# Routed-expert stage: the eight-block pipeline carried across turn boundaries on the tensor, scalar and vector engines, and the slot-row loads moved to the sync queue

A Trainium2 kernel in raw Bass, reviewed for correctness before it was run.

## The reference

~~~python
import numpy as np
import jax
import jax.numpy as jnp
def _softmax(x, axis=-1):
    return jax.nn.softmax(x, axis=axis)
def _gelu(x):
    return jax.nn.gelu(x, approximate=True)
def _silu(x):
    return jax.nn.silu(x)
def _sigmoid(x):
    return jax.nn.sigmoid(x)
def _layernorm(x, axis=-1, eps=1e-05):
    m = jnp.mean(x, axis=axis, keepdims=True)
    v = jnp.var(x, axis=axis, keepdims=True)
    return (x - m) / jnp.sqrt(v + eps)
def _scatter_add(tgt, idx, src, axis=0):
    return tgt.at[idx].add(src)
def _segment_sum(src, seg, n):
    return jax.ops.segment_sum(src, seg, n)
kernel_name = 'mk_prb_d2_jaxref_r4_63808b'
def setup_inputs(seed: int=0):
    np.random.seed(seed)
    _w = jnp.asarray
    def _L0_attn_setup():
        import jax, jax.numpy as jnp
        import numpy as np
        LN_EPS = 1e-05
        key = jax.random.key(seed)
        k_u, k_B, k_C = jax.random.split(key, 3)
        Bsz, L, d_model, d_state = (8, 1024, 256, 64)
        u = jax.random.normal(k_u, (Bsz, L, d_model), dtype=jnp.float32)
        log_neg_real = -0.5 * jnp.ones((d_state,), jnp.float32)
        imag = jnp.arange(1, d_state + 1, dtype=jnp.float32)
        B_mat = jax.random.normal(k_B, (d_state, d_model), jnp.float32) / d_model ** 0.5
        C_mat = jax.random.normal(k_C, (d_model, d_state), jnp.float32) / d_state ** 0.5
        D = jnp.zeros((d_model,), jnp.float32)
        gamma = jnp.ones((d_model,), jnp.float32)
        beta = jnp.zeros((d_model,), jnp.float32)
        return {'u': u, 'log_neg_real': log_neg_real, 'imag': imag, 'B_mat': B_mat, 'C_mat': C_mat, 'D': D, 'gamma': gamma, 'beta': beta}
    _L0_attn_in = _L0_attn_setup()
    def _L0_ffn_setup():
        import jax, jax.numpy as jnp
        import numpy as np
        from jax import lax
        HIDDEN = 256
        INTER = 128
        E = 64
        K = 6
        G = 8
        TG = 4
        NSH = 2
        ISH = INTER * NSH
        def _moe_forward(hidden_states, gate_w, gate_bias, eg_w, eu_w, ed_w, sg_w, su_w, sd_w):
            B, S, H = hidden_states.shape
            x = hidden_states.reshape(-1, H)
            T = x.shape[0]
            shared = jax.nn.silu(x @ sg_w.T) * (x @ su_w.T) @ sd_w.T
            logits = x @ gate_w.T
            scores = jax.nn.sigmoid(logits) + gate_bias
            group_scores = scores.reshape(T, G, E // G).max(axis=-1)
            _, sel_groups = lax.top_k(group_scores, TG)
            group_mask = jnp.zeros((T, G), scores.dtype).at[jnp.arange(T)[:, None], sel_groups].set(1.0)
            mask = jnp.repeat(group_mask, E // G, axis=1)
            masked_scores = scores * mask
            topk_w, topk_i = lax.top_k(masked_scores, K)
            topk_w = topk_w / (topk_w.sum(axis=-1, keepdims=True) + 1e-08)
            comb = jnp.zeros((T, E), x.dtype).at[jnp.arange(T)[:, None], topk_i].add(topk_w)
            h = jax.nn.silu(jnp.einsum('th,eih->eti', x, eg_w)) * jnp.einsum('th,eih->eti', x, eu_w)
            routed = jnp.einsum('eti,ehi,te->th', h, ed_w, comb)
            return (shared + routed).reshape(B, S, H)
        key = jax.random.key(seed)
        ks = jax.random.split(key, 9)
        s = 0.02
        return {'hidden_states': jax.random.normal(ks[0], (1, 256, HIDDEN), jnp.float32), 'gate_w': jax.random.normal(ks[1], (E, HIDDEN), jnp.float32) * s, 'gate_bias': jnp.zeros((E,), jnp.float32), 'eg_w': jax.random.normal(ks[2], (E, INTER, HIDDEN), jnp.float32) * s, 'eu_w': jax.random.normal(ks[3], (E, INTER, HIDDEN), jnp.float32) * s, 'ed_w': jax.random.normal(ks[4], (E, HIDDEN, INTER), jnp.float32) * s, 'sg_w': jax.random.normal(ks[5], (ISH, HIDDEN), jnp.float32) * s, 'su_w': jax.random.normal(ks[6], (ISH, HIDDEN), jnp.float32) * s, 'sd_w': jax.random.normal(ks[7], (HIDDEN, ISH), jnp.float32) * s}
    _L0_ffn_in = _L0_ffn_setup()
    def _L1_attn_setup():
        import jax, jax.numpy as jnp
        import numpy as np
        B, S, D = (4, 512, 256)
        H, C = (16, 64)
        HID = H * C
        key = jax.random.key(seed)
        ks = jax.random.split(key, 9)
        scale = 0.02
        return {'x': jax.random.normal(ks[0], (B, S, D), dtype=jnp.float32), 'Wq': jax.random.normal(ks[1], (D, HID), dtype=jnp.float32) * scale, 'bq': jnp.zeros((HID,), dtype=jnp.float32), 'Wk': jax.random.normal(ks[2], (D, HID), dtype=jnp.float32) * scale, 'bk': jnp.zeros((HID,), dtype=jnp.float32), 'Wv': jax.random.normal(ks[3], (D, HID), dtype=jnp.float32) * scale, 'bv': jnp.zeros((HID,), dtype=jnp.float32), 'Wo': jax.random.normal(ks[4], (HID, D), dtype=jnp.float32) * scale, 'bo': jnp.zeros((D,), dtype=jnp.float32)}
    _L1_attn_in = _L1_attn_setup()
    def _L1_ffn_setup():
        import jax, jax.numpy as jnp
        import numpy as np
        DIM = 256
        HIDDEN = 768
        SCALE = 1.0 / 127.0
        def _dequant(w_int, dtype):
            return w_int.astype(dtype) * jnp.asarray(SCALE, dtype)
        key = jax.random.key(seed)
        k_x, k_g, k_u, k_d = jax.random.split(key, 4)
        x = jax.random.normal(k_x, (4, 512, DIM), dtype=jnp.float32)
        w_gate = jax.random.randint(k_g, (HIDDEN, DIM), -127, 128, dtype=jnp.int32)
        w_up = jax.random.randint(k_u, (HIDDEN, DIM), -127, 128, dtype=jnp.int32)
        w_down = jax.random.randint(k_d, (DIM, HIDDEN), -127, 128, dtype=jnp.int32)
        return {'x': x, 'w_gate': w_gate, 'w_up': w_up, 'w_down': w_down}
    _L1_ffn_in = _L1_ffn_setup()
    _d = {'L0_attn_u': _L0_attn_in['u'], 'L0_attn_log_neg_real': _L0_attn_in['log_neg_real'], 'L0_attn_imag': _L0_attn_in['imag'], 'L0_attn_B_mat': _L0_attn_in['B_mat'], 'L0_attn_C_mat': _L0_attn_in['C_mat'], 'L0_attn_D': _L0_attn_in['D'], 'L0_attn_gamma': _L0_attn_in['gamma'], 'L0_attn_beta': _L0_attn_in['beta'], 'L0_ffn_gate_w': _L0_ffn_in['gate_w'], 'L0_ffn_gate_bias': _L0_ffn_in['gate_bias'], 'L0_ffn_eg_w': _L0_ffn_in['eg_w'], 'L0_ffn_eu_w': _L0_ffn_in['eu_w'], 'L0_ffn_ed_w': _L0_ffn_in['ed_w'], 'L0_ffn_sg_w': _L0_ffn_in['sg_w'], 'L0_ffn_su_w': _L0_ffn_in['su_w'], 'L0_ffn_sd_w': _L0_ffn_in['sd_w'], 'L1_attn_Wq': _L1_attn_in['Wq'], 'L1_attn_bq': _L1_attn_in['bq'], 'L1_attn_Wk': _L1_attn_in['Wk'], 'L1_attn_bk': _L1_attn_in['bk'], 'L1_attn_Wv': _L1_attn_in['Wv'], 'L1_attn_bv': _L1_attn_in['bv'], 'L1_attn_Wo': _L1_attn_in['Wo'], 'L1_attn_bo': _L1_attn_in['bo'], 'L1_ffn_w_gate': _L1_ffn_in['w_gate'], 'L1_ffn_w_up': _L1_ffn_in['w_up'], 'L1_ffn_w_down': _L1_ffn_in['w_down']}
    _x0 = _d['L0_attn_u']
    _d['L0_attn_u'] = jax.random.normal(jax.random.fold_in(jax.random.key(seed), 1), (4, 1024, 256), dtype=_x0.dtype)
    del _x0
    return _d
def reference(L0_attn_u, L0_attn_log_neg_real, L0_attn_imag, L0_attn_B_mat, L0_attn_C_mat, L0_attn_D, L0_attn_gamma, L0_attn_beta, L0_ffn_gate_w, L0_ffn_gate_bias, L0_ffn_eg_w, L0_ffn_eu_w, L0_ffn_ed_w, L0_ffn_sg_w, L0_ffn_su_w, L0_ffn_sd_w, L1_attn_Wq, L1_attn_bq, L1_attn_Wk, L1_attn_bk, L1_attn_Wv, L1_attn_bv, L1_attn_Wo, L1_attn_bo, L1_ffn_w_gate, L1_ffn_w_up, L1_ffn_w_down):
    def _L0_attn_ref(u, log_neg_real, imag, B_mat, C_mat, D, gamma, beta):
        import jax, jax.numpy as jnp
        import numpy as np
        LN_EPS = 1e-05
        Bsz, L, d_model = u.shape
        d_state = log_neg_real.shape[0]
        a = jax.lax.complex(-jnp.exp(log_neg_real), imag)
        a_bar = jnp.exp(a)
        b_bar = ((a_bar - 1.0) / a)[:, None] * B_mat.astype(a.dtype)
        Bu = jnp.einsum('bld,nd->bln', u.astype(a.dtype), b_bar)
        def step(h, x_t):
            h = h * a_bar + x_t
            return (h, h)
        h0 = jnp.zeros((Bsz, d_state), a.dtype)
        _, hs = jax.lax.scan(step, h0, jnp.swapaxes(Bu, 0, 1))
        hs = jnp.swapaxes(hs, 0, 1)
        y = jnp.einsum('bln,dn->bld', hs, C_mat.astype(a.dtype)).real + D * u
        x = u + y
        mu = jnp.mean(x, axis=-1, keepdims=True)
        var = jnp.mean((x - mu) ** 2, axis=-1, keepdims=True)
        return (x - mu) * jax.lax.rsqrt(var + LN_EPS) * gamma + beta
    def _L0_ffn_ref(hidden_states, gate_w, gate_bias, eg_w, eu_w, ed_w, sg_w, su_w, sd_w):
        import jax, jax.numpy as jnp
        import numpy as np
        from jax import lax
        HIDDEN = 256
        INTER = 128
        E = 64
        K = 6
        G = 8
        TG = 4
        NSH = 2
        ISH = INTER * NSH
        def _moe_forward(hidden_states, gate_w, gate_bias, eg_w, eu_w, ed_w, sg_w, su_w, sd_w):
            B, S, H = hidden_states.shape
            x = hidden_states.reshape(-1, H)
            T = x.shape[0]
            shared = jax.nn.silu(x @ sg_w.T) * (x @ su_w.T) @ sd_w.T
            logits = x @ gate_w.T
            scores = jax.nn.sigmoid(logits) + gate_bias
            group_scores = scores.reshape(T, G, E // G).max(axis=-1)
            _, sel_groups = lax.top_k(group_scores, TG)
            group_mask = jnp.zeros((T, G), scores.dtype).at[jnp.arange(T)[:, None], sel_groups].set(1.0)
            mask = jnp.repeat(group_mask, E // G, axis=1)
            masked_scores = scores * mask
            topk_w, topk_i = lax.top_k(masked_scores, K)
            topk_w = topk_w / (topk_w.sum(axis=-1, keepdims=True) + 1e-08)
            comb = jnp.zeros((T, E), x.dtype).at[jnp.arange(T)[:, None], topk_i].add(topk_w)
            h = jax.nn.silu(jnp.einsum('th,eih->eti', x, eg_w)) * jnp.einsum('th,eih->eti', x, eu_w)
            routed = jnp.einsum('eti,ehi,te->th', h, ed_w, comb)
            return (shared + routed).reshape(B, S, H)
        return _moe_forward(hidden_states, gate_w, gate_bias, eg_w, eu_w, ed_w, sg_w, su_w, sd_w)
    def _L1_attn_ref(x, Wq, bq, Wk, bk, Wv, bv, Wo, bo):
        import jax, jax.numpy as jnp
        import numpy as np
        B, S, D = (4, 512, 256)
        H, C = (16, 64)
        HID = H * C
        b, s, _ = x.shape
        inv_sqrt_c = jnp.asarray(1.0 / C ** 0.5, dtype=x.dtype)
        Q = (x @ Wq + bq).reshape(b, s, H, C) * inv_sqrt_c
        K = (x @ Wk + bk).reshape(b, s, H, C)
        V = (x @ Wv + bv).reshape(b, s, H, C)
        scores = jnp.einsum('bshq,bshk->bshqk', Q, K)
        mask = jnp.triu(jnp.ones((C, C), dtype=bool), 1)
        scores = jnp.where(mask, jnp.asarray(-jnp.inf, scores.dtype), scores)
        w = jax.nn.softmax(scores, axis=-1)
        attn = jnp.einsum('bshqk,bshk->bshq', w, V)
        attn = attn.reshape(b, s, HID)
        return attn @ Wo + bo
    def _L1_ffn_ref(x, w_gate, w_up, w_down):
        import jax, jax.numpy as jnp
        import numpy as np
        DIM = 256
        HIDDEN = 768
        SCALE = 1.0 / 127.0
        def _dequant(w_int, dtype):
            return w_int.astype(dtype) * jnp.asarray(SCALE, dtype)
        wg = _dequant(w_gate, x.dtype)
        wu = _dequant(w_up, x.dtype)
        wd = _dequant(w_down, x.dtype)
        gate = jnp.einsum('bsd,hd->bsh', x, wg)
        up = jnp.einsum('bsd,hd->bsh', x, wu)
        h = jax.nn.silu(gate) * up
        return jnp.einsum('bsh,dh->bsd', h, wd)
    x = L0_attn_u
    xn = _layernorm(x, axis=-1)
    x = x + _L0_attn_ref(xn, L0_attn_log_neg_real, L0_attn_imag, L0_attn_B_mat, L0_attn_C_mat, L0_attn_D, L0_attn_gamma, L0_attn_beta) + _L0_ffn_ref(xn, L0_ffn_gate_w, L0_ffn_gate_bias, L0_ffn_eg_w, L0_ffn_eu_w, L0_ffn_ed_w, L0_ffn_sg_w, L0_ffn_su_w, L0_ffn_sd_w)
    xn = _layernorm(x, axis=-1)
    x = x + _L1_attn_ref(xn, L1_attn_Wq, L1_attn_bq, L1_attn_Wk, L1_attn_bk, L1_attn_Wv, L1_attn_bv, L1_attn_Wo, L1_attn_bo) + _L1_ffn_ref(xn, L1_ffn_w_gate, L1_ffn_w_up, L1_ffn_w_down)
    return x
_drawn_inputs = setup_inputs
def setup_inputs(seed=0):
    import zlib
    import numpy as np
    out = dict(_drawn_inputs(seed))
    spreads = {'L0_attn_log_neg_real': (-0.5, 0.6),
     'L0_attn_D': (0.0, 0.1),
     'L0_attn_gamma': (1.0, 0.2),
     'L0_attn_beta': (0.0, 0.269),
     'L0_ffn_gate_bias': (0.0, 0.8),
     'L1_attn_bq': (0.0, 2.0),
     'L1_attn_bk': (0.0, 2.0),
     'L1_attn_bv': (0.0, 2.0),
     'L1_attn_bo': (0.0, 2.0)}
    factors = {'L0_ffn_gate_w': 8.0,
     'L0_ffn_eg_w': 8.0,
     'L0_ffn_eu_w': 8.0,
     'L0_ffn_ed_w': 8.0,
     'L0_ffn_sg_w': 4.821,
     'L0_ffn_su_w': 4.775,
     'L0_ffn_sd_w': 4.776,
     'L1_attn_Wq': 64.0,
     'L1_attn_Wk': 64.0,
     'L1_attn_Wv': 64.0,
     'L1_attn_Wo': 64.0}
    for name, (base, spread) in spreads.items():
        noise = np.random.default_rng([zlib.crc32(name.encode()), seed]).standard_normal(out[name].shape)
        drawn = base * np.exp(spread * noise) if base else spread * noise
        out[name] = jnp.asarray(drawn.astype(out[name].dtype))
    for name, factor in factors.items():
        out[name] = (out[name] * factor).astype(out[name].dtype)
    return out
~~~

## The kernel before

This version passed the check below.

Parts that the change does not touch are left out, as marked.

~~~python
import math
from contextlib import ExitStack
import concourse.bass as bass
from concourse import mybir
ALU = mybir.AluOpType
ACT = mybir.ActivationFunctionType
AX = mybir.AxisListType
F32 = mybir.dt.float32
BF16 = mybir.dt.bfloat16
I32 = mybir.dt.int32
P = 128
BATCH, SEQ, D = 4, 1024, 256
T = BATCH * SEQ
NT = T // P
DC = D // P
NS = 64
E, GROUPS, TOPG, TOPK = 64, 8, 4, 6
EG = E // GROUPS
INTER = 128
NSH = 2
SLOT_BLOCKS = T * TOPK // P + E
SLOTS = SLOT_BLOCKS * P
ROW = D + 2 * TOPK
STREAM = 32
FILLS, ZERO_ROW = 16, 4 * ROW
H, C = 16, 64
HC = H * C
HID = 768
HT = HID // P
EPS = 1e-5
LOG_SEQ = 10
TWO_PI_HI, TWO_PI_MID, TWO_PI_LO = 6.28125, 0.0019350051879882812, 3.019916050561733e-07
ROUND_MAGIC = 12582912.0
INV_TWO_PI = 0.15915494309189535
def view(ap, dims, offset=0):
    return bass.AP(tensor=ap.tensor, offset=ap.offset + offset, ap=[list(ap.ap[0])] + [list(d) for d in dims])
def wait(eng, sem, value):
    if isinstance(value, int) and value <= 0:
        return
    eng.wait_ge(sem, value)
def settle(eng, sem):
    eng.sem_inc(sem, 1)
class Chain:
# ... lines 44 to 53 left out
class Alloc:
    def __init__(self, nc, ctx, tag):
        self.nc, self.ctx, self.tag = nc, ctx, tag
    def sb(self, name, shape, dt=F32):
        return self.ctx.enter_context(self.nc.sbuf_tensor(f"{self.tag}_{name}", shape, dt))
    def ps(self, name, shape=(P, 512), dt=F32):
        return self.ctx.enter_context(self.nc.psum_tensor(f"{self.tag}_{name}", list(shape), dt))
    def sem(self, name):
        return self.ctx.enter_context(self.nc.semaphore(f"{self.tag}_{name}"))
# ... lines 63 to 95 left out
QUARTER = NT // 4
EARLY_TILES = 1
def scatter_tiles(nc, k, scratch, tiles):
    for n in tiles:
        for j in range(TOPK):
            nc.gpsimd.indirect_dma_start(
                scratch["slot_x"], bass.IndirectOffsetOnAxis(ap=k.slot[:, n, j:j + 1], axis=0),
                k.xn[:, n, :], None).then_inc(k.scattered, 16)
def normalise_and_route(nc, k, io, scratch):
    with ExitStack() as ctx:
        a = Alloc(nc, ctx, "rt")
# ... lines 107 to 134 left out
        with nc.Block() as block:
            @block.sync
            def _(sp):
                def load_x(q):
                    sp.dma_start(k.x[:, tiles(q), :], tokens(io["u"])[:, tiles(q), :]).then_inc(x_in[q], 16)
                load_x(0)
                sp.dma_start(gate_wT[:], io["gate_wT"].rearrange("(c p) e -> p c e", p=P)).then_inc(w_in, 16)
# ... lines 142 to 163 left out
            def _(pool):
                nc.gpsimd.memset(k.zeros[:], 0.0).then_inc(zeroed, 1)
                nc.gpsimd.iota(tail_base[:], [[P * TOPK, NT], [1, TOPK]], base=1 - T * TOPK, channel_multiplier=TOPK,
                               allow_small_or_imprecise_dtypes=True).then_inc(tailed, 1)
                nc.gpsimd.memset(keep[:], 1.0).then_inc(masks, 1)
                nc.gpsimd.memset(keep_t[:], 1.0).then_inc(masks, 1)
                pool.wait_ge(masks, 2)
                nc.gpsimd.memset(view(keep[:], [[E, QUARTER]]), 0.0).then_inc(masks, 1)
                nc.gpsimd.memset(keep_t[:, :, 0], 0.0).then_inc(masks, 1)
                c = Chain(pool, pool_step)
# ... lines 174 to 183 left out
            def _(act):
                lag = QUARTER + 2
                for n in range(NT + 3):
                    if n < NT:
                        act.wait_ge(turned, n + 1)
                        nc.scalar.copy(k.xnT[:, :, n * P:(n + 1) * P], turn[n % 4]).then_inc(evacuated, 1)
                    if n >= lag and (n - lag) % QUARTER == 0:
                        q = (n - lag) // QUARTER
# ... lines 192 to 194 left out
            def _(pe):
# ... lines 196 to 203 left out
                for n in range(NT + 2):
                    if n < NT:
                        pe.wait_ge(xn_done, n + 1)
                        wait(pe, evacuated, n - 3)
                        for c in range(DC):
                            ins = nc.tensor.transpose(turn[n % 4][:, c, :], k.xn[:, n, c * P:(c + 1) * P], k.ident[:])
                        ins.then_inc(turned, 1)
                    if n >= 2:
                        score_tile(n - 2)
                for q in range(4):
                    pe.wait_ge(sel_done, q + 1)
                    nc.tensor.matmul(cum[q], k.upper[:], sel[:, tiles(q), :], start=True, stop=True)
                    nc.tensor.matmul(all_[q], k.ones[:], sel[:, tiles(q), :], start=True, stop=True).then_inc(cum_done, 1)
                pe.wait_ge(diag_done, 2)
                nc.tensor.matmul(block_of, k.ones[:], diag[:].rearrange("p c b -> p (c b)"), start=True, stop=True
                                 ).then_inc(bexp_done, 1)
            @block.vector
            def _(dve):
                v = nc.vector
                c = Chain(dve, dve_step)
                def measure(q):
                    dve.wait_ge(x_in[q], 16)
                    for n in range(q * QUARTER, (q + 1) * QUARTER):
                        c.mark(v.bn_stats(stats[:, n, :], k.x[:, n, :]))
# ... lines 228 to 325 left out
def recurrence_and_shared(nc, k, io, scratch):
    with ExitStack() as ctx:
# ... lines 328 to 351 left out
        HALF = SEQ // 512
        with nc.Block() as block:
            W_ALL = 16 * 14
            ROOT_AT = 28
            @block.scalar
            def _(act):
# ... lines 358 to 365 left out
                def silu(q):
                    for i in range(NSH):
                        n = q * NSH + i
                        act.wait_ge(g_done, n + 1)
                        wait(act, sh_done, n - 1)
                        nc.scalar.activation(sg[:, n % 2, :], gps[:], ACT.Silu).then_inc(silu_done, 1)
                silu(0)
                silu(1)
                for b in range(BATCH):
                    if b < BATCH - 1:
                        silu(2 * b + 2)
                    for n in range(8 * b, 8 * b + 8):
                        act.wait_ge(y_done, n + 1)
                        nc.scalar.copy(xs[:, n, :], y[n % 2][:, 0:D]).then_inc(u_done, 1)
                    if b < BATCH - 1:
                        silu(2 * b + 3)
            @block.gpsimd
            def _(pool):
                c = Chain(pool, pool_step)
                for g, (low, high) in enumerate(((EARLY_TILES, ROOT_AT), (ROOT_AT, NT))):
                    scatter_tiles(nc, k, scratch, range(low, high))
                    pool.wait_ge(moments, (g + 1) * NT // 2)
                    part = slice(g * NT // 2, (g + 1) * NT // 2)
# ... lines 389 to 391 left out
                pool.wait_ge(scattered, 16 * NT * TOPK)
            @block.vector
            def _(dve):
                v = nc.vector
                c = Chain(dve, dve_step)
                dve.wait_ge(w_in, W_ALL)
# ... lines 398 to 474 left out
                for b in range(BATCH):
# ... lines 476 to 480 left out
                    if b >= 2:
                        dve.wait_ge(y_done, 8 * (b - 1))
                    c(v.tensor_tensor_scan(hs[:, b % 2, :], r.to_broadcast([P, SEQ]), bu[:, b % 2, :], 0.0,
                                           ALU.mult, ALU.add))
# ... lines 485 to 506 left out
            def _(pe):
# ... lines 508 to 516 left out
                def outputs(b):
                    pe.wait_ge(hs_done, b + 1)
                    pe.wait_ge(diag_done, DC)
                    for j in range(8):
                        n = 8 * b + j
                        wait(pe, u_done, n - 1)
                        nc.tensor.matmul(y[n % 2][:, 0:D], hs[:, b % 2, j * P:(j + 1) * P], cT[:], start=True, stop=False)
                        for h in range(DC):
                            ins = nc.tensor.matmul(y[n % 2][:, h * P:(h + 1) * P], k.xnT[:, h, n * P:(n + 1) * P],
                                                   diag[:, h, :], start=False, stop=(h == DC - 1))
                        ins.then_inc(y_done, 1)
                def up(q):
                    for i in range(NSH):
                        n = q * NSH + i
# ... lines 531 to 536 left out
                        ins.then_inc(g_done, 1)
                def down(q):
                    pe.wait_ge(sh_done, NSH * (q + 1))
                    for j in range(4):
                        n = 4 * q + j
                        wait(pe, sy_free, n - 1)
                        for i in range(NSH):
                            nc.tensor.matmul(sy[n % 2][:, 0:D], sh[:, q % 2, i, j * P:(j + 1) * P], sdT[:, i, :],
                                             start=(i == 0), stop=False)
                        nc.tensor.matmul(sy[n % 2][:, 0:D], k.ones[0:1, :], beta[0:1, :], start=False, stop=True
                                         ).then_inc(sy_done, 1)
                up(0)
                states_in(0)
                down(0)
                up(1)
                down(1)
                for b in range(BATCH):
                    if b < BATCH - 1:
                        up(2 * b + 2)
                        states_in(b + 1)
                    outputs(b)
                    if b < BATCH - 1:
                        down(2 * b + 2)
                        up(2 * b + 3)
                        down(2 * b + 3)
def routed_experts(nc, k, io, scratch):
    RING, HALF_RING = SLOT_BLOCKS // STREAM, SLOT_BLOCKS // STREAM // 2
    TURNS = STREAM
    with ExitStack() as ctx:
        a = Alloc(nc, ctx, "moe")
        w = [a.sb(f"w{j}", [P, 3 * D]) for j in range(RING)]
        xr = a.sb("x", [P, RING, ROW])
        xT = [a.sb(f"xT{j}", [P, DC, P]) for j in range(RING)]
        gate = [a.sb(f"gate{j}", [P, P]) for j in range(RING)]
        hid = [a.sb(f"hid{j}", [P, P]) for j in range(RING)]
        yo = [a.sb(f"yo{j}", [P, D]) for j in range(RING)]
        own = a.sb("own", [P, 2, RING])
        hit, found = a.sb("hit", [P, RING, TOPK]), a.sb("found", [P, RING])
        row = [a.sb(f"row{u}", [P, RING], I32) for u in range(2)]
        tr = [a.ps(f"tr{j}", [P, DC, P]) for j in range(2)]
        gu = [a.ps(f"gu{j}", [P, 2, P]) for j in range(2)]
        yp = [a.ps(f"yp{j}", [P, D]) for j in range(2)]
        turned, xT_ready, gu_done, gate_ready, hid_ready, y_done, y_ready = (
            a.sem(s) for s in ("turned", "xT", "gu", "gate", "hid", "y_done", "y_ready"))
        numbered, hit_done, weighed, reduced, rows_known, moved = (
            a.sem(s) for s in ("numbered", "hit", "weighed", "reduced", "rows_known", "moved"))
        w_in, x_in, y_out = ([a.sem(f"{s}{j}") for j in range(RING)] for s in ("w_in", "x_in", "y_out"))
        act_settled = a.sem("act_settled")
        def done(i, j):
            return i * RING + (j + 1)
        def block_loop(eng, blocks):
            blocks(0)
            with eng.Fori(1, TURNS) as i:
                blocks(i)
        with nc.Block() as block:
            @block.gpsimd
            def _(pool):
                nc.gpsimd.iota(own[:, 0, :], [[STREAM * P, RING]], base=1, channel_multiplier=1,
                               allow_small_or_imprecise_dtypes=True).then_inc(numbered, 1)
                nc.gpsimd.iota(own[:, 1, :], [[STREAM * P, RING]], base=T * TOPK, channel_multiplier=1,
                               allow_small_or_imprecise_dtypes=True).then_inc(numbered, 1)
                pool.wait_ge(numbered, 2)
                for i in range(TURNS):
                    for j in range(RING):
                        if j % HALF_RING == 0:
                            pool.wait_ge(rows_known, 2 * i + j // HALF_RING + 1)
                        pool.wait_ge(y_ready, done(i, j))
                        pool.indirect_dma_start(scratch["picked"],
                                                bass.IndirectOffsetOnAxis(ap=row[i % 2][:, j:j + 1], axis=0),
                                                yo[j][:], None).then_inc(y_out[j], 16)
                for j in range(RING):
                    pool.wait_ge(y_out[j], 16 * TURNS)
            @block.tensor
            def _(pe):
                def turn(j, i):
                    pe.wait_ge(x_in[j], i * 16 + 16)
                    wait(pe, xT_ready, done(i, j) - 2)
                    for c in range(DC):
                        ins = nc.tensor.transpose(tr[j % 2][:, c, :], xr[:, j, c * P:(c + 1) * P], k.ident[:])
                    ins.then_inc(turned, 1)
                def up(j, i):
                    pe.wait_ge(xT_ready, done(i, j))
                    pe.wait_ge(w_in[j], i * 16 + 16)
                    wait(pe, hid_ready, done(i, j) - 2)
                    for s in range(2):
                        for c in range(DC):
                            ins = nc.tensor.matmul(gu[j % 2][:, s, :], w[j][:, (2 * s + c) * P:(2 * s + c + 1) * P],
                                                   xT[j][:, c, :], start=(c == 0), stop=(c == DC - 1))
                    ins.then_inc(gu_done, 1)
                def down(j, i):
                    pe.wait_ge(hid_ready, done(i, j))
                    wait(pe, y_ready, done(i, j) - 2)
                    nc.tensor.matmul(yp[j % 2][:], hid[j][:], w[j][:, 2 * D:3 * D], start=True,
                                     stop=True).then_inc(y_done, 1)
                def blocks(i):
                    for j in range(RING + 2):
                        if j < RING:
                            turn(j, i)
                        if 1 <= j <= RING:
                            up(j - 1, i)
                        if j >= 2:
                            down(j - 2, i)
                block_loop(pe, blocks)
            @block.scalar
            def _(act):
                x_rows = scratch["slot_x"].rearrange("(b p) d -> p b d", p=P)
                def load_x(i, j):
                    if not isinstance(i, int) or i:
                        act.wait_ge(turned, done(i, j) - RING)
                        act.wait_ge(weighed, i * 2 + (j // HALF_RING - 1))
                        settle(act, act_settled)
                    act.dma_start(xr[:, j:j + 1, :], x_rows[:, bass.ds(i + j * STREAM, 1), :]).then_inc(x_in[j], 16)
                def blocks(i, first=False, last=False):
                    for j in range(RING + 1):
                        if j < RING:
                            act.wait_ge(gu_done, done(i, j))
                            wait(act, hid_ready, done(i, j) - RING)
                            nc.scalar.activation(gate[j][:], gu[j % 2][:, 0, :], ACT.Silu).then_inc(gate_ready, 1)
                        if j >= 1:
                            act.wait_ge(y_done, done(i, j - 1))
                            wait(act, y_out[j - 1], i * 16)
                            nc.scalar.copy(yo[j - 1][:], yp[(j - 1) % 2][:]).then_inc(y_ready, 1)
                        if j in (1, 2) and not first:
                            load_x(i, 2 * j + 2)
                            load_x(i, 2 * j + 3)
                        if j in (5, 6) and not last:
                            load_x(i + 1, 2 * j - 10)
                            load_x(i + 1, 2 * j - 9)
                for j in range(RING):
                    load_x(0, j)
                blocks(0, first=True)
                with act.Fori(1, TURNS - 1) as i:
                    blocks(i)
                blocks(TURNS - 1, last=True)
            @block.vector
            def _(dve):
                def find(i, u, h, step):
                    part, n = slice(h * HALF_RING, (h + 1) * HALF_RING), i * 2 + h
                    if step == 0:
                        wait(dve, moved, n - 1)
                        nc.vector.tensor_tensor(hit[:, part, :], xr[:, part, D:D + TOPK],
                                                view(own[:, 0, part], [[1, HALF_RING], [0, TOPK]]), ALU.is_equal
                                                ).then_inc(hit_done, 1)
                    elif step == 1:
                        dve.wait_ge(hit_done, n + 1)
                        nc.vector.tensor_tensor(hit[:, part, :], hit[:, part, :], xr[:, part, D + TOPK:ROW], ALU.mult
                                                ).then_inc(weighed, 1)
                    elif step == 2:
                        dve.wait_ge(weighed, n + 1)
                        nc.vector.tensor_reduce(found[:, part], hit[:, part, :], AX.X, ALU.add).then_inc(reduced, 1)
                    else:
                        dve.wait_ge(reduced, n + 1)
                        for j in range(h * HALF_RING, (h + 1) * HALF_RING):
                            wait(dve, y_out[j], i * 16 - 16)
                        nc.vector.tensor_tensor(row[u][:, part], found[:, part], own[:, 1, part], ALU.add
                                                ).then_inc(rows_known, 1)
                        dve.wait_ge(rows_known, n + 1)
                        nc.vector.tensor_scalar(own[:, :, part], own[:, :, part], float(P), None, ALU.add
                                                ).then_inc(moved, 1)
                FIND = {0: (1, (0, 1)), 1: (1, (2, 3)), 4: (0, (0, 1)), 5: (0, (2, 3))}
                def turn(i, u):
                    for j in range(RING + 1):
                        if j < RING:
                            dve.wait_ge(turned, done(i, j))
                            wait(dve, gu_done, done(i, j) - RING)
                            nc.vector.tensor_copy(xT[j][:], tr[j % 2][:]).then_inc(xT_ready, 1)
                        if j >= 1:
                            dve.wait_ge(gate_ready, done(i, j - 1))
                            wait(dve, y_done, done(i, j - 1) - RING)
                            nc.vector.tensor_tensor(hid[j - 1][:], gate[j - 1][:], gu[(j - 1) % 2][:, 1, :],
                                                    ALU.mult).then_inc(hid_ready, 1)
                        if j in FIND:
                            h, steps = FIND[j]
                            for step in steps:
                                if h == 0:
                                    find(i, u, 0, step)
                                elif not (isinstance(i, int) and i == 0):
                                    find(i - 1, 1 - u, 1, step)
                dve.wait_ge(numbered, 2)
                for i in range(2):
                    turn(i, i)
                with dve.Fori(1, TURNS // 2) as i:
                    for u in range(2):
                        turn(i * 2 + u, u)
                for step in range(4):
                    find(TURNS - 1, 1, 1, step)
            @block.sync
            def _(sp):
                w_rows = io["experts"].rearrange("(e p) d -> p e d", p=P)
                def load_w(i, j):
                    wait(sp, y_done, done(i, j) - RING)
                    at = bass.ds(i + j * STREAM, 1)
                    fetch = sp.value_load(k.fetch[0:1, at], min_val=0, max_val=2 * E - 1)
                    sp.dma_start(w[j][:].unsqueeze(1), w_rows[:, bass.ds(fetch // 2, 1), :], cond=fetch % 2
                                 ).then_inc(w_in[j], 16)
                def turn_in(i):
                    for j in range(RING):
                        load_w(i, j)
                block_loop(sp, turn_in)
def combine(nc, k, io, scratch):
    with ExitStack() as ctx:
        a = Alloc(nc, ctx, "cmb")
        RING, TURN_RING, GROUP, LATE, DIAG = 5, 4, 4, 2, 5
        AFTER = GROUP + LATE + 1
        y = [a.sb(f"y{j}", [P, TOPK, D]) for j in range(RING)]
        diag = [a.sb(f"diag{i}", [P, DIAG, P]) for i in range(4)]
        bo = a.sb("bo", [P, D])
        stats, mv, rstd = a.sb("stats", [P, NT, 6]), a.sb("mv", [P, NT, 2]), a.sb("rstd", [P, NT])
        xT = a.sb("xT", [P, TURN_RING, DC, P])
        stage = [a.sb(f"stage{i}", [P, DC * HID], I32) for i in range(3)]
        rest = a.sb("rest", [P, 3 * HC])
        tr = [a.ps(f"tr{j}", [P, DC, P]) for j in range(2)]
        acc = [a.ps(f"acc{j}") for j in range(2)]
        first_done, diag_ready, acc_done, summed, moments, pow_done, xn_done, turned, evacuated = (
            a.sem(s) for s in ("first", "diag", "acc", "summed", "moments", "pow", "xn", "turned", "evac"))
        x2_done, x2_out, bo_in, w_in, dequant = (a.sem(s) for s in ("x2", "x2_out", "bo_in", "w_in", "dequant"))
        y_in, xT_out = [a.sem(f"y_in{j}") for j in range(RING)], [a.sem(f"xT_out{j}") for j in range(TURN_RING)]
        dve_step, pool_step = a.sem("dve"), a.sem("pool")
        members = lambda g: slice(g * GROUP, (g + 1) * GROUP)
        with nc.Block() as block:
            @block.gpsimd
            def _(pool):
                c = Chain(pool, pool_step)
                for g in range(NT // GROUP):
                    pool.wait_ge(moments, (g + 1) * GROUP)
                    c(nc.gpsimd.tensor_scalar(rstd[:, members(g)], mv[:, members(g), 1], EPS, None, ALU.add))
                    nc.gpsimd.tensor_tensor(rstd[:, members(g)], rstd[:, members(g)], k.minus_half[:, members(g)],
                                            ALU.pow).then_inc(pow_done, 1)
            @block.vector
            def _(dve):
                v = nc.vector
                c = Chain(dve, dve_step)
                def dequantise(i):
                    w = (k.wgT, k.wuT, k.wdT)[i]
                    v.tensor_scalar(w[:].rearrange("p c n -> p (c n)"), stage[i][:], 1.0 / 127.0, None,
                                    ALU.mult).then_inc(dequant, 1)
                parts = k.bias[:].rearrange("p w n -> p (w n)")
                def weights(step):
                    if step == 0:
                        dve.wait_ge(w_in, 160)
                        c.mark(v.memset(k.keep_max[:], 0.0))
                        c.mark(v.memset(k.keep_min[:], 0.0))
                        c.mark(v.memset(k.part_rows[:], 0.0))
                        c.mark(v.tensor_copy(parts, rest[:]))
                    elif step == 1:
                        c.join()
                        c.mark(v.memset(k.keep_max[:, :, 0], -3.0e38))
# ... lines 784 to 786 left out
                        c.mark(v.tensor_tensor(rest[:], rest[:], parts, ALU.subtract))
                    elif step == 2:
                        c(v.tensor_copy(parts[64:128, :], rest[64:128, :]))
                    elif step == 3:
                        c(v.tensor_tensor(rest[64:128, :], rest[64:128, :], parts[64:128, :], ALU.subtract))
                    elif step == 4:
                        c(v.tensor_copy(parts[96:128, :], rest[96:128, :]))
                    else:
# ... lines 795 to 812 left out
                for n in range(NT):
# ... lines 814 to 820 left out
                    if n % GROUP == GROUP - 1:
                        c.join()
                        for i in range(n + 1 - GROUP, n + 1):
                            v.bn_aggr(mv[:, i, :], stats[:, i, :]).then_inc(moments, 1)
                    if n >= GROUP + LATE and (n - LATE) % GROUP == 0:
                        normalise((n - LATE) // GROUP - 1)
                    if n >= NT // 4 and n % 2 == 1 and (n - NT // 4) // 2 < 8:
                        weights((n - NT // 4) // 2)
                normalise(NT // GROUP - 1)
                dve.wait_ge(dequant, 3)
            @block.tensor
            def _(pe):
                for n in range(NT + AFTER):
# ... lines 834 to 841 left out
                    if n >= AFTER:
# ... lines 843 to 845 left out
                        for c in range(DC):
                            ins = nc.tensor.transpose(tr[i % 2][:, c, :], k.xn[:, i, c * P:(c + 1) * P], k.ident[:])
                        ins.then_inc(turned, 1)
            @block.scalar
            def _(act):
# ... lines 851 to 858 left out
                for n in range(NT + AFTER):
                    if n + 2 < NT:
                        weigh(n + 2)
                    if n >= AFTER:
                        i = n - AFTER
                        act.wait_ge(turned, i + 1)
                        wait(act, xT_out[i % TURN_RING], 16 * (i // TURN_RING))
                        nc.scalar.copy(xT[:, i % TURN_RING], tr[i % 2][:]).then_inc(evacuated, 1)
                        act.wait_ge(evacuated, i + 1)
                        act.dma_start(scratch["xT"][i], xT[:, i % TURN_RING].rearrange("p c t -> p (c t)")
                                      ).then_inc(xT_out[i % TURN_RING], 16)
            @block.sync
            def _(sp):
                picked = scratch["picked"][0:T * TOPK, :].rearrange("(n p j) d -> n p (j d)", p=P, j=TOPK)
                def load(n):
                    wait(sp, summed, n - RING + 1)
                    sp.dma_start(y[n % RING][:].rearrange("p j d -> p (j d)"), picked[n]).then_inc(y_in[n % RING], 16)
                def store(g):
                    sp.wait_ge(x2_done, g + 1)
                    sp.dma_start(tokens(scratch["x2"])[:, members(g), :], k.x[:, members(g), :]).then_inc(x2_out, 16)
                for n in range(RING):
                    load(n)
# ... lines 881 to 889 left out
                for n in range(RING, NT):
                    load(n)
                    if n % GROUP == 0 and n >= 3 * GROUP:
                        store(n // GROUP - 3)
                for g in range(NT // GROUP - 3, NT // GROUP):
                    store(g)
                sp.wait_ge(evacuated, NT)
                sp.dma_start(scratch["xT"][NT], xT[:, TURN_RING - 1].rearrange("p c t -> p (c t)")
                             ).then_inc(xT_out[TURN_RING - 1], 16)
                sp.wait_ge(x2_out, 16 * NT // GROUP)
                for j in range(TURN_RING):
                    sp.wait_ge(xT_out[j], 16 * (NT // TURN_RING + (j == TURN_RING - 1)))
HU = H // 2
BLK = 16
NB = C // BLK
FRAME, FRAME_W = (C + 3) * HU, (BLK + 4) * HU
QL = (C + 4) * HU
HALF = C * HU
# ... lines 908 to 913 left out
CHUNKS = plan_chunks()
NCH = len(CHUNKS)
def held_by(c):
    a, r, rows, n = CHUNKS[c]
    for back in range(1, NCH + 1):
        b, low, held, m = CHUNKS[(c - back) % NCH]
        if (a == 3) == (b == 3) and low < r + rows and r < low + held:
            return c - back
HELD_BY = [held_by(c) for c in range(NCH)]
NUP = HT // 2
USES = {"K1": 1, "Q1": 2, "V1": 3, "U0": 4, "K0": 5, "Q0": 6, "V0": 7, "U1": 8, "U2": 9}
NWORK = len(USES)
LAG = 3
def attention_and_ffn(nc, k, io, scratch):
    with ExitStack() as ctx:
# ... lines 929 to 934 left out
        kk, vv, k_low, k_top, fall = (a.sb(s, [P, HALF]) for s in ("k", "v", "k_low", "k_top", "fall"))
        xT = [a.sb(f"xT{i}", [P, DC, P]) for i in range(2)]
        x2 = a.sb("x2", [P, D])
        log_den, inv, inv2 = (a.sb(s, [P, NB * P]) for s in ("log_den", "inv", "inv2"))
        attnT = a.sb("attnT", [P, HC // P, P])
        gu_sb = a.sb("gu_sb", [P, NUP, 2, 2, P])
        hid = a.sb("hid", [P, NUP, 2, P])
        out_sb = a.sb("out_sb", [P, D])
        num, den = [a.ps(f"num{i}") for i in range(2)], [a.ps(f"den{i}") for i in range(2)]
# ... lines 944 to 955 left out
        def unit_loop(eng, unit):
# ... lines 957 to 959 left out
            with eng.Fori(1, NT // 2) as i:
                for u in range(2):
                    for h in range(2):
                        unit(i * 2 + u, u, h)
        def first(t):
            return isinstance(t, int) and t == 0
        def count(n, c):
# ... lines 967 to 995 left out
        with nc.Block() as block:
            @block.sync
            def _(sp):
                def load(t, u):
# ... lines 1000 to 1002 left out
                    sp.dma_start(xT[u][:].rearrange("p c t -> p (c t)"),
                                 scratch["xT"][bass.ds(t, 1)].rearrange("o p n -> (o p) n")).then_inc(xT_in[u], 16)
                def finish(t):
                    wait(sp, y_ready, t)
                    settle(sp, settled)
                    sp.dma_start(x2[:], tokens(scratch["x2"])[:, bass.ds(t, 1), :].rearrange("p o d -> p (o d)")
                                 ).then_inc(x2_in, 16)
                    sp.wait_ge(y_ready, t + 1)
                    settle(sp, settled)
                    sp.dma_start(tokens(io["out"])[:, bass.ds(t, 1), :].rearrange("p o d -> p (o d)"), out_sb[:]
                                 ).then_inc(y_out, 16)
                def unit(t, u, h):
                    if h == 0:
# ... lines 1016 to 1020 left out
                finish(NT - 1)
                sp.wait_ge(y_out, 16 * NT)
            @block.gpsimd
            def _(pool):
                def maxima(n, h, step):
# ... lines 1026 to 1035 left out
                    else:
                        pool.wait_ge(max_step, n * 3 + 2)
                        nc.gpsimd.tensor_tensor(m[h][:, 0:HALF], m[h][:, 0:HALF], fall[:], ALU.subtract
                                                ).then_inc(max_step, 1)
                def gated(t):
                    pool.wait_ge(silu_done, t + 1)
                    nc.gpsimd.tensor_tensor(hid[:], hid[:], gu_sb[:, :, 1], ALU.mult).then_inc(hid_done, 1)
                MAXIMA = ({11: 0, 13: 1, 14: 2}, {7: 0, 10: 1, 14: 2})
                GATED = (1, 15)
# ... lines 1045 to 1060 left out
            def _(act):
                def keep_k(n, use):
                    act.wait_ge(work_done, use)
                    wait(act, kp_ready, n)
                    nc.scalar.copy(view(kk[:], [[HU, C], [1, HU]]), view(work[:], [[1, C], [C, HU]])).then_inc(k_out, 1)
                def keep_q(n, h, use):
                    act.wait_ge(work_done, use)
# ... lines 1068 to 1073 left out
                def keep_v(n, use):
                    act.wait_ge(work_done, use)
                    wait(act, vp_ready, n)
                    nc.scalar.copy(vv[:], work[:]).then_inc(v_out, 1)
                def keep_up(t, r, use):
                    act.wait_ge(work_done, use)
                    wait(act, hid_done, t)
                    nc.scalar.copy(gu_sb[:, r].rearrange("p s h t -> p (s h t)"), work[:]).then_inc(up_out, 1)
                def show_k(n):
                    act.wait_ge(k_out, n + 1)
                    wait(act, mult_done, n * NCH)
                    nc.scalar.copy(kp[:], kk[:]).then_inc(kp_ready, 1)
                def show_v(n):
                    act.wait_ge(v_out, n + 1)
                    wait(act, pv_done, n * NCH)
                    nc.scalar.copy(vp[:], vv[:]).then_inc(vp_ready, 1)
                def reciprocal(n, h):
                    act.wait_ge(den_done, count(n, NCH - 1))
# ... lines 1092 to 1095 left out
                def silu(t):
                    act.wait_ge(up_out, t * NUP + NUP)
                    wait(act, acc_done, t)
                    nc.scalar.activation(hid[:], gu_sb[:, :, 0], ACT.Silu).then_inc(silu_done, 1)
                KEEP_K, KEEP_Q, KEEP_V = (1, 1), (6, 6), (10, 10)
                KEEP_UP = {(1, 0): 0, (1, 11): 1, (1, 13): 2}
                SHOW_V, SHOW_K, SUMS, SILU = (0, 0), (13, 13), (2, 3), (1, 14)
# ... lines 1103 to 1133 left out
            def _(dve):
# ... lines 1135 to 1173 left out
                def output(t):
                    dve.wait_ge(acc_done, t + 1)
                    dve.wait_ge(x2_in, 16 * (t + 1))
                    wait(dve, y_out, 16 * t)
                    v.tensor_tensor(out_sb[:], misc[:, 0:D], x2[:], ALU.add).then_inc(y_ready, 1)
                SCAN = ({4: 0, 5: 1}, {4: 0, 5: 1})
                DIVIDE = ({10: 0, 12: 1, 13: 2}, {7: 0, 10: 1, 13: 2})
                OUTPUT = (1, 6)
# ... lines 1182 to 1206 left out
            def _(pe):
# ... lines 1208 to 1211 left out
                def project_high(u, which, half):
                    nc.tensor.matmul(work[:], xT[u][:, 1, :], wqkv[which][:, 1, half * 512:half * 512 + 512],
                                     start=False, stop=False)
                    nc.tensor.matmul(work[:], part_rows[:], bias[:, which, half * 512:half * 512 + 512],
                                     start=False, stop=True).then_inc(work_done, 1)
                def up(u, r, s):
                    w = (wgT, wuT)[s]
                    for h in range(2):
# ... lines 1220 to 1240 left out
                def sum_num(n, h, c):
# ... lines 1242 to 1244 left out
                    sum_rows(num[h], pv_all, c).then_inc(num_done, 1)
                def down(t, step):
                    if step == 0:
                        pe.wait_ge(hid_done, t + 1)
                        wait(pe, y_ready, t)
                    if step < 3:
                        for i in (2 * step, 2 * step + 1):
# ... lines 1252 to 1261 left out
                K_LOW, K_HIGH, Q_LOW, Q_HIGH, V_LOW, V_HIGH = (0, 0), (0, 0), (2, 3), (3, 4), (5, 5), (6, 6)
                UP = {(0, 11): ((0, 0),), (0, 13): ((0, 1),), (1, 7): ((1, 0), (1, 1)), (1, 8): ((2, 0), (2, 1))}
                DOWN = {(0, 0): (0, 1), (0, 8): (2, 3), (0, 15): (4,), (1, 0): (5,), (1, 2): (6,)}
# ... lines 1265 to 1319 left out
def lay_out_shared(k, a):
# ... lines 1321 to 1336 left out
    k.bias, k.part_rows = a.sb("bias", [P, 3, HC], BF16), a.sb("part_rows", [P, P], BF16)
def build(nc, io, scratch):
    k = Shared()
    with ExitStack() as outer:
# ... lines 1341 to 1359 left out
def kernel(**inputs):
# ... lines 1361 to 1386 left out
    io = {n: nc.dram_tensor(n, v.shape, mybir.dt.from_np(v.dtype), kind="ExternalInput").ap()
          for n, v in arrays.items()}
    io["out"] = nc.dram_tensor("out", (T, D), F32, kind="ExternalOutput").ap()
    scratch = {n: nc.dram_tensor(n, shape, F32).ap() for n, shape in (
# ... lines 1391 to 1396 left out
~~~

## The change

The expert loop previously drained its transpose, up, gate, down and keep stages at the end of each turn of eight blocks. This version lets the last stages of one turn run inside the first steps of the next, with a short tail after the loops. It also takes the `slot_x` row loads off the scalar engine, so that engine only runs Silu and evacuates outputs. The sync engine now issues both weight and row loads, interleaved so that rows 0 to 3 precede the weight loads that must wait for the previous turn's last blocks.

~~~diff
--- before.py
+++ after.py
@@ -580,9 +580,9 @@
             a.sem(s) for s in ("turned", "xT", "gu", "gate", "hid", "y_done", "y_ready"))
         numbered, hit_done, weighed, reduced, rows_known, moved = (
             a.sem(s) for s in ("numbered", "hit", "weighed", "reduced", "rows_known", "moved"))
         w_in, x_in, y_out = ([a.sem(f"{s}{j}") for j in range(RING)] for s in ("w_in", "x_in", "y_out"))
-        act_settled = a.sem("act_settled")
+        sp_settled = a.sem("sp_settled")
         def done(i, j):
             return i * RING + (j + 1)
         def block_loop(eng, blocks):
             blocks(0)
@@ -628,47 +628,43 @@
                     wait(pe, y_ready, done(i, j) - 2)
                     nc.tensor.matmul(yp[j % 2][:], hid[j][:], w[j][:, 2 * D:3 * D], start=True,
                                      stop=True).then_inc(y_done, 1)
                 def blocks(i):
-                    for j in range(RING + 2):
-                        if j < RING:
-                            turn(j, i)
-                        if 1 <= j <= RING:
+                    begun = not (isinstance(i, int) and i == 0)
+                    for j in range(RING):
+                        turn(j, i)
+                        if j >= 1:
                             up(j - 1, i)
+                        elif begun:
+                            up(RING - 1, i - 1)
                         if j >= 2:
                             down(j - 2, i)
+                        elif begun:
+                            down(j + RING - 2, i - 1)
                 block_loop(pe, blocks)
+                up(RING - 1, TURNS - 1)
+                down(RING - 2, TURNS - 1)
+                down(RING - 1, TURNS - 1)
             @block.scalar
             def _(act):
-                x_rows = scratch["slot_x"].rearrange("(b p) d -> p b d", p=P)
-                def load_x(i, j):
-                    if not isinstance(i, int) or i:
-                        act.wait_ge(turned, done(i, j) - RING)
-                        act.wait_ge(weighed, i * 2 + (j // HALF_RING - 1))
-                        settle(act, act_settled)
-                    act.dma_start(xr[:, j:j + 1, :], x_rows[:, bass.ds(i + j * STREAM, 1), :]).then_inc(x_in[j], 16)
-                def blocks(i, first=False, last=False):
-                    for j in range(RING + 1):
-                        if j < RING:
-                            act.wait_ge(gu_done, done(i, j))
-                            wait(act, hid_ready, done(i, j) - RING)
-                            nc.scalar.activation(gate[j][:], gu[j % 2][:, 0, :], ACT.Silu).then_inc(gate_ready, 1)
+                def keep(i, j):
+                    act.wait_ge(y_done, done(i, j))
+                    wait(act, y_out[j], i * 16)
+                    nc.scalar.copy(yo[j][:], yp[j % 2][:]).then_inc(y_ready, 1)
+                def blocks(i):
+                    for j in range(RING):
+                        act.wait_ge(gu_done, done(i, j))
+                        wait(act, hid_ready, done(i, j) - RING)
+                        nc.scalar.activation(gate[j][:], gu[j % 2][:, 0, :], ACT.Silu).then_inc(gate_ready, 1)
                         if j >= 1:
-                            act.wait_ge(y_done, done(i, j - 1))
-                            wait(act, y_out[j - 1], i * 16)
-                            nc.scalar.copy(yo[j - 1][:], yp[(j - 1) % 2][:]).then_inc(y_ready, 1)
-                        if j in (1, 2) and not first:
-                            load_x(i, 2 * j + 2)
-                            load_x(i, 2 * j + 3)
-                        if j in (5, 6) and not last:
-                            load_x(i + 1, 2 * j - 10)
-                            load_x(i + 1, 2 * j - 9)
-                for j in range(RING):
-                    load_x(0, j)
-                blocks(0, first=True)
-                with act.Fori(1, TURNS - 1) as i:
+                            keep(i, j - 1)
+                        elif not (isinstance(i, int) and i == 0):
+                            keep(i - 1, RING - 1)
+                blocks(0)
+                blocks(1)
+                with act.Fori(2, TURNS) as i:
                     blocks(i)
-                blocks(TURNS - 1, last=True)
+                keep(TURNS - 1, RING - 1)
             @block.vector
             def _(dve):
                 def find(i, u, h, step):
                     part, n = slice(h * HALF_RING, (h + 1) * HALF_RING), i * 2 + h
@@ -693,19 +689,21 @@
                         dve.wait_ge(rows_known, n + 1)
                         nc.vector.tensor_scalar(own[:, :, part], own[:, :, part], float(P), None, ALU.add
                                                 ).then_inc(moved, 1)
                 FIND = {0: (1, (0, 1)), 1: (1, (2, 3)), 4: (0, (0, 1)), 5: (0, (2, 3))}
+                def gated(i, j):
+                    dve.wait_ge(gate_ready, done(i, j))
+                    wait(dve, y_done, done(i, j) - RING)
+                    nc.vector.tensor_tensor(hid[j][:], gate[j][:], gu[j % 2][:, 1, :], ALU.mult).then_inc(hid_ready, 1)
                 def turn(i, u):
-                    for j in range(RING + 1):
-                        if j < RING:
-                            dve.wait_ge(turned, done(i, j))
-                            wait(dve, gu_done, done(i, j) - RING)
-                            nc.vector.tensor_copy(xT[j][:], tr[j % 2][:]).then_inc(xT_ready, 1)
+                    for j in range(RING):
+                        dve.wait_ge(turned, done(i, j))
+                        wait(dve, gu_done, done(i, j) - RING)
+                        nc.vector.tensor_copy(xT[j][:], tr[j % 2][:]).then_inc(xT_ready, 1)
                         if j >= 1:
-                            dve.wait_ge(gate_ready, done(i, j - 1))
-                            wait(dve, y_done, done(i, j - 1) - RING)
-                            nc.vector.tensor_tensor(hid[j - 1][:], gate[j - 1][:], gu[(j - 1) % 2][:, 1, :],
-                                                    ALU.mult).then_inc(hid_ready, 1)
+                            gated(i, j - 1)
+                        elif not (isinstance(i, int) and i == 0):
+                            gated(i - 1, RING - 1)
                         if j in FIND:
                             h, steps = FIND[j]
                             for step in steps:
                                 if h == 0:
@@ -717,22 +715,36 @@
                     turn(i, i)
                 with dve.Fori(1, TURNS // 2) as i:
                     for u in range(2):
                         turn(i * 2 + u, u)
+                gated(TURNS - 1, RING - 1)
                 for step in range(4):
                     find(TURNS - 1, 1, 1, step)
             @block.sync
             def _(sp):
+                x_rows = scratch["slot_x"].rearrange("(b p) d -> p b d", p=P)
                 w_rows = io["experts"].rearrange("(e p) d -> p e d", p=P)
+                def load_x(i, j):
+                    if not isinstance(i, int) or i:
+                        sp.wait_ge(turned, done(i, j) - RING)
+                        sp.wait_ge(weighed, i * 2 + (j // HALF_RING - 1))
+                        settle(sp, sp_settled)
+                    sp.dma_start(xr[:, j:j + 1, :], x_rows[:, bass.ds(i + j * STREAM, 1), :]).then_inc(x_in[j], 16)
                 def load_w(i, j):
                     wait(sp, y_done, done(i, j) - RING)
                     at = bass.ds(i + j * STREAM, 1)
                     fetch = sp.value_load(k.fetch[0:1, at], min_val=0, max_val=2 * E - 1)
                     sp.dma_start(w[j][:].unsqueeze(1), w_rows[:, bass.ds(fetch // 2, 1), :], cond=fetch % 2
                                  ).then_inc(w_in[j], 16)
                 def turn_in(i):
-                    for j in range(RING):
+                    for j in (0, 1, 2):
                         load_w(i, j)
+                    for j in (0, 1, 2, 3):
+                        load_x(i, j)
+                    for j in (3, 4, 5, 6, 7):
+                        load_w(i, j)
+                    for j in (4, 5, 6, 7):
+                        load_x(i, j)
                 block_loop(sp, turn_in)
 def combine(nc, k, io, scratch):
     with ExitStack() as ctx:
         a = Alloc(nc, ctx, "cmb")
~~~

## The check

The check is the build for the chip, then a run in the instruction-level simulator with its race detector on. The run must end, and the outputs must be finite and agree with the reference within bounds. The ways it can end:

A. it passes
B. a data race: two accesses to the same memory (SBUF, PSUM or DRAM) that nothing orders, a PSUM bank conflict among them
C. a semaphore race: a wait that different increments can meet, or an increment or clear that is not ordered with a wait and can change what the wait sees
D. deadlock or hang: instructions wait on each other for ever, whether the build finds the cycle, the simulator stops, or the run times out
E. NaN or inf turns up in an output or on the way
F. wrong values: finite, but they differ from the reference by more than the check allows
G. a read of memory that was never written or still holds another tile's data, or an access out of bounds
H. the build refuses the kernel: no space, an operand or instruction that the hardware rules do not allow, or a check of the builder such as low-precision accumulation
I. the chip stops the program with an error

## The review, before the run

Sizes: `SLOT_BLOCKS` = 192 + 64 = 256, so `RING` = 8, `HALF_RING` = 4, `TURNS` = 32. `done(i, j)` runs from 1 to 256.

**Sync queue order (least trusted).** One in-order queue now holds two load streams, so a wait in one can starve the other. Turn i issues w0-2, x0-3, w3-7, x4-7.
- `load_w(i, 7)` waits for `y_done >= done(i-1, 7)`. That `down(7, i-1)` now runs in PE turn i at j = 1, after `turn(0, i)`, `turn(1, i)` and `up(0, i)`. These need x0, x1 and w0 of turn i, all issued earlier.
- `load_w(i, 6)` needs `down(6, i-1)`, at PE turn i, j = 0, which needs only x0.
- `load_x(i, 0..3)` needs `weighed >= 2i-1`, from `find(i-1, h=0)` at DVE turn i-1, j = 4. That needs x4 of turn i-1, already issued.
- `load_x(i, 4..7)` needs `weighed >= 2i`, from `find(i-1, h=1)` at DVE turn i, j = 0. That follows `gated(i-1, 7)`, whose `up(7, i-1)` sits at PE turn i, j = 0.

No cycle. In turn 0 the w waits are zero or below and `load_x` has none. With i = 1, w6 needs `y_done` 7 and w7 needs 8. Both come from PE `blocks(1)`: 7 after x0 of turn 1, 8 after x0, x1 and w0 of turn 1.

**Counts and order of increments.** PE emits `up(7, i-1)` before `up(0, i)`, and `down(6, i-1)`, `down(7, i-1)` before `down(0, i)`. `gu_done` and `y_done` therefore still rise in block order. The tail `up(7)`, `down(6)`, `down(7)` brings both to 256. ACT ends with `keep(31, 7)` and DVE with `gated(31, 7)`, so `y_ready` and `hid_ready` reach 256. Pool's final `16 * TURNS` wait is met.

**First-trip values.** `blocks(1)` is static on ACT, so `keep(0, 7)` skips its zero wait. The loop starts at i = 2 with `y_out[7] >= 16`. `turn(1, 1)` is static on DVE. In PE's loop at i = 1, the `up(7, 0)` wait is 8 - 2 = 6.

**Buffer reuse.**
- `xr[j]`: `load_x` waits for `turned` (the PE read) and `weighed` (the second DVE read, itself behind `hit_done`). These are the same conditions as before.
- `find` sees loaded rows through `turned`: h = 0 runs after `turned(i, 4)`, and h = 1 after `turned(i-1, 7)`.
- `w[j]`: `y_done` of the prior turn covers both `up` and `down`.
- `gate[j]`, `hid[j]` and `xT[j]` keep their eight-back waits on `hid_ready`, `y_done` and `gu_done`.
- `yo[j]`: `wait(act, y_out[j], i * 16)` is kept.
- `row[u]`: the parity in `find(i - 1, 1 - u, ...)` is unchanged, and the last call uses u = 1 for turn 31.

**PSUM.** `tr`, `gu` and `yp` alternate on j % 2, and eight is even, so the two-back waits hold across turns. The overlap of turn j, up j-1 and down j-2 already existed inside a turn. Accumulation groups remain sequential on PE.

**DMA semaphores.** Each `x_in[j]` load follows a `turned` that PE raised after waiting for the previous load. `w_in[j]` and `y_out[j]` are likewise single-flight, so no two transfers can fill one wait. The Trainium skill's DMA page asks for one semaphore per in-flight slot, and this holds. `sp_settled` is never waited on.

**ACT to DVE to Pool.** `keep(i, 4)` needs scatter (i-1, 4), hence `rows_known` 2i at DVE turn i, j = 1. ACT reaches that keep at j = 5, after the gate DVE needs.

**Build and numerics.** Shapes, views and the plain row copy are unchanged; SP already issued dynamic loads. SP's loop body carries more register expressions, a small build risk. The arithmetic is the same.

Chances: A 92%, B 2%, C 1%, D 2%, E 0.5%, F 0.5%, G 0.5%, H 1%, I 0.5%.

Forecast: A

## The result

The version passed the check. It also gave the right result on a Trainium2 chip.

## Why

**The sync queue.** This is the riskiest place, because one in-order queue now carries both load streams. Turn i issues w0 to w2, x0 to x3, w3 to w7, then x4 to x7.

The late weight waits are the tight ones. `wait(sp, y_done, done(i, j) - RING)` asks for 8i-1 at j = 6 and 8i at j = 7. In turn 1 these are 7 and 8.

On PE the order at the start of turn i is `turn(0, i)`, `up(7, i-1)`, `down(6, i-1)`, `turn(1, i)`, `up(0, i)`, `down(7, i-1)`. Together the last two downs therefore need x0, x1 and w0 of turn i. All three are ahead of w6 and w7 on the queue, so the queue moves.

A small slip would have been to keep the old `for j in range(RING): load_w(i, j)` and put the row loads after it (not run). On SP, w6 would stand before x0. On PE, `turn(0, i)` stands before `down(6, i-1)`. SP at w6 would wait for that down, while PE at `turn(0, i)` would wait for `x_in[0]`, whose load sits behind w6. By the code this closes a cycle in turn 1.

**Row loads and their second reader.** `xr` is read by PE's transposes and by DVE's `find`. The moved `load_x` keeps both guards: `turned` of the previous turn and `weighed`.
- Rows 0 to 3 need `weighed` at 2i-1, raised at j = 4 of DVE's turn i-1.
- Rows 4 to 7 need 2i, raised at j = 0 of DVE's turn i. That point lies behind `turned` for block 0 of turn i and behind `gated(i - 1, RING - 1)`. Both need x0 of turn i, so rows 4 to 7 must come after row 0 on the queue, and they do.

**Counts over the turn boundary.** The semaphores count blocks in order, so the carried stages must keep that order. PE runs `up(RING - 1, i - 1)` before `up(0, i)`, and the two carried downs before `down(0, i)`. The tails `up(RING - 1, TURNS - 1)`, the two downs, `keep(TURNS - 1, RING - 1)` and `gated(TURNS - 1, RING - 1)` bring `gu_done`, `y_done`, `y_ready` and `hid_ready` to 256. Without the last `keep`, Pool's wait for the last block's `y_ready` would never be met (not run).

**PSUM.** `tr`, `gu` and `yp` alternate by j % 2, and the waits look two blocks back. With eight blocks a turn the parity continues over the boundary. For example `up(0, i)` writes `gu[0]` after `hid_ready` reaches 8i-1, which is block 6 of turn i-1, the previous user of that buffer.

**First trips.** ACT runs `blocks(0)` and `blocks(1)` unrolled and starts `Fori` at 2. The wait on `y_out[7]` in `keep(0, 7)` is then an integer zero and is skipped. The loop's own smallest value for that wait is 16. Starting at 1 would have handed `wait` an expression that equals zero, which its `isinstance(value, int)` test does not skip. DVE's first looped trip already makes such a wait, on `y_out[j]` for `i * 16 - 16` in `find(i - 1, 1 - u, 1, step)`, and this version passed.

**Scatter path.** `keep(i, 4)` needs the scatter of (i-1, 4), which needs `rows_known` at 2i from j = 1 of DVE's turn i. ACT reaches that keep at j = 5, after it has issued the gates DVE needs by then.

**Not settled.** The pass and the right result on the chip show that the order works. They do not show how much time is gained, nor which of the slips named above the checks would have reported first.

## On a chip

One fault that depends on real DMA timing is two transfers in flight on one semaphore filling each other's count, which the Trainium skill's page "DMA: Bandwidth & Descriptors" describes as seen on trn2. The code closes this one by keeping `x_in`, `w_in` and `y_out` per slot with one transfer in flight each, and the version did give the right result on a chip.

## The review in hindsight

The review was right. The deciding step was treating the merged sync queue as the place of least trust and following w6 and w7 back: "These need x0, x1 and w0 of turn i, all issued earlier." That dependency is new, since the old PE loop drained its downs inside the same turn, and it is one that the order in `turn_in` must respect. It also separated rows 4 to 7, which need `weighed` at 2i, from rows 0 to 3, which need only 2i-1. The counts at the tail and on the unrolled first trips were worked with numbers, which answered the hang cases where a count falls short.

It could have added that the plain order, all weights and then all rows, closes a cycle. That would have shown that x0 must stand ahead of w6, and x0, x1 and w0 ahead of w7; the split is one order that does this. This is an omission, not an error.

## What to carry to other kernels

When stages of one turn are carried into the next, list for each engine what now stands in front of the carried stage, since its completion has come to depend on the next turn's loads. When two load streams are merged on one in-order queue, check every wait in that queue against the loads still behind it, with real counts for the first looped trip. Then check that the carried stages keep the block order of each counting semaphore, and that a tail after the loop brings every count to its final value.
